# A change to a kernel

A Trainium2 kernel in raw Bass. Each change is traced through the code before it is run; then its result is given, and at the end why.

## The inputs

The reference program's inputs, by name, type and shape:

~~~text
x: float32 [4, 512, 512]
ctx_1024: float32 [4, 512, 256]
L0_attn_w_atten: float32 [1536, 512]
L0_attn_w_proj: float32 [512, 512]
L0_xattn_Wq: float32 [128, 256]
L0_xattn_bq: float32 [128]
L0_xattn_Wk: float32 [128, 256]
L0_xattn_bk: float32 [128]
L0_ffn_W_router: float32 [512, 8]
L0_ffn_We_gate: float32 [8, 512, 352]
L0_ffn_We_up: float32 [8, 512, 352]
L0_ffn_We_down: float32 [8, 352, 512]
L0_ffn_Ws_gate: float32 [512, 704]
L0_ffn_Ws_up: float32 [512, 704]
L0_ffn_Ws_down: float32 [704, 512]
~~~

## The kernel

This version passes the check below. Parts that the changes do not touch are left out, as marked.

~~~python
from contextlib import ExitStack
import numpy as np
import concourse.bass as bass
from concourse import mybir
P = 128
F32 = mybir.dt.float32
F32R = mybir.dt.float32r
I32 = mybir.dt.int32
ALU = mybir.AluOpType
ACT = mybir.ActivationFunctionType
AX_X = mybir.AxisListType.X
BATCHES, TOKENS, DIM = 4, 512, 512
CTX = 256
HEADS, HDIM = 16, 32
EXPERTS, EDIM = 8, 352
SHARED = 2
SLOTS = EXPERTS + SHARED
TT = TOKENS // P
TILES = BATCHES * TT
CC = DIM // P
GROUPS = HEADS * HDIM // P
GH = P // HDIM
STEPS = GROUPS * TT
LEAST = 2
ROUTED_TILES = 2 * TILES + 2 * (EXPERTS - 2)
SLOT_COLS = ROUTED_TILES + 2
GU_SIZE, D_SIZE = SLOTS * 2 * DIM * EDIM, SLOTS * EDIM * DIM
EXP_LAG, DIVIDE_LAG, TURN_LAG, WEIGH_LAG = 1, 2, 3, 4
HCHUNKS = [(f * P, min(P, EDIM - f * P)) for f in range((EDIM + P - 1) // P)]
NF = len(HCHUNKS)
EPS = 1e-5
SCALE = float(HDIM) ** -0.5
MASKED = -1e30
LOWEST = -3e38
def build(nc, x, ctxT, waT, wpT, wqT, wkT, bq, bk, wr, we, cosT, sinT, out):
    with ExitStack() as stack:
        def sb(name, shape, dt=F32):
            return stack.enter_context(nc.sbuf_tensor(name, shape, dt))
        def sem(name):
            return stack.enter_context(nc.semaphore(name))
        acc = sb("acc", [P, TILES, DIM])
        ident = sb("ident", [P, P])
# ... lines 43 to 46 left out
        xn3_d = nc.dram_tensor("xn3_d", [BATCHES * TOKENS, DIM], F32).ap()
        y_d = nc.dram_tensor("y_d", [ROUTED_TILES * P, DIM], F32).ap()
        attention = stack.enter_context(ExitStack())
        def sb(name, shape, dt=F32):
            return attention.enter_context(nc.sbuf_tensor(name, shape, dt))
# ... lines 52 to 60 left out
        v_sb = sb("v_sb", [P, TT, DIM])
        qs = sb("qs", [3 * HDIM, 2, GH, TOKENS], F32R)
        ks = sb("ks", [3 * HDIM, 2, GH, TOKENS], F32R)
        assert WEIGH_LAG == TT
        probs = [sb(f"probs{i}", [P, GH, (i + 1) * P]) for i in range(TT)]
        probsT = [sb(f"probsT{i}", [P, GH, (TT - 1 + i) * P]) for i in range(2)]
        mx = sb("mx", [P, 2, GH])
        nb = sb("nb", [P, 2, GH])
        sums = sb("sums", [P, 2, GH])
        rsum = sb("rsum", [P, 2, GH])
        ctx_sb = sb("ctx_sb", [P, CTX // P, TOKENS])
        wp_sb = sb("wp_sb", [P, CC, DIM])
        wq_sb = sb("wq_sb", [P, CTX // P, P])
        wk_sb = sb("wk_sb", [P, CTX // P, P])
        wr_sb = sb("wr_sb", [P, CC, EXPERTS])
        bias_sb = sb("bias_sb", [P, 2])
        iota8 = sb("iota8", [P, TT, EXPERTS])
        stats = sb("stats", [P, TT, 6])
        mv = sb("mv", [P, TT, 2])
# ... lines 80 to 83 left out
        yT = sb("yT", [P, GROUPS, TOKENS])
# ... lines 85 to 98 left out
        def sb(name, shape, dt=F32):
            return stack.enter_context(nc.sbuf_tensor(name, shape, dt))
# ... lines 101 to 131 left out
        G_BANK, U_BANK, HT_BANK, Y_BANK, COUNT_BANK = 0, 1, 2, 5, 7
# ... lines 133 to 144 left out
        both = sb("both", [P, TILES, EXPERTS])
        tots = sb("tots", [P, TILES, EXPERTS])
        before = sb("before", [P, TILES + 1, EXPERTS])
# ... lines 148 to 159 left out
        ps = stack.enter_context(nc.psum_tensor("ps", [P, 8, 512], F32))
        S_BANK, T_BANK, O_BANK, QK_BANK, X_BANK = 0, 2, 4, 5, 6
        PROJ_BANKS = (S_BANK, S_BANK + 1, X_BANK, X_BANK + 1)
        NEXT_BANK = QK_BANK
        V_BANKS = (O_BANK, T_BANK, T_BANK + 1, O_BANK)
        VALUES = {3 * t + at: (t, chunks) for t in range(TT) for at, chunks in enumerate(((0, 1), (2,), (3,)))}
        VALUE_COPIES = {3 * t + 3: t for t in range(TT)}
        QK_PLACES = {0: (0, (0, 1)), 1: (0, (2, 3)), 3: (1, (0, 1)), 4: (1, (2, 3))}
        ROPE_PLACES = {2: (0, (0,)), 4: (0, (1,)), 5: (1, (0,)), 7: (1, (1,))}
        CTX_QK = {1: 0, 2: 1}
        LN2_TURNS = {4: (0,), 5: (1,), 7: (2,), 8: (3,)}
        ENERGIES = {10: (0,), 11: (1,), 20: (2,), 21: (3,)}
        E_MAX, E_EXP, E_DIVIDE, E_TURN, E_COPY = 1, 2, 4, 5, 7
        MIXES = {28 + TT * t + c: (t, c) for t in range(TT) for c in range(TT)}
        MIX_ADDS = {28 + TT * t + TT: (t,) for t in range(TT)}
# ... lines 175 to 179 left out
        ROUTES = {56 + t: t for t in range(TT)}
        ROUTE, END_ROUTE = 64, 60
        CROSS_PLACES = END_ROUTE + 2
        NEXT_STATS = {22: (0, 1), 23: (2, 3)}
        NEXT_VARIANCE = 24
        NEXT_SCALES = {26: 0, 27: 1, 29: 2, 30: 3}
        NEXT_TURNS = {40: 0, 42: 1, 44: 2, 46: 3}
        NEXT_QK = 48
        PROJECTIONS = {64 + (GROUPS - 1) * t + g: (t, g) for t in range(TT) for g in range(GROUPS - 1)}
        SPLIT_PLACES = (56, 60, 64, 68, 72, 76)
        CONSTS, LANE_PART = 7, 4
        SHARED_PLACES = 1 + 3 * TILES
        NEXT_SPLIT = 15
        ROUTE_PLACE = CROSS_PLACES // 2 - 1
        BOTH_PLACE, COUNT_PLACE, SUM_PLACE, EXPERT_PLACE, SLOT_PLACE, LANE_PLACE = 33, 34, 35, 36, 37, 38
        TABLE_PLACE = LANE_PLACE + 2 * TILES // LANE_PART
        LAG = 2
        def shared_step(place):
            return divmod(place - 1, 3)
        def second_ln(b):
            return b * 3 - 1
        def next_ln(b):
            return 1 if isinstance(b, int) and b == 0 else b * 3
        def third_ln(b, last):
            return b * 3 if last else b * 3 + 1
        def route_place(p):
            return END_ROUTE if isinstance(p, int) and p == BATCHES - 1 else ROUTE
        END_LN = 3 * BATCHES - 2
        def queries_keys(place, b, last, table):
            group, at = divmod(place, STEPS)
            if at in table and group + 1 < GROUPS:
                yield (b, group + 1) + table[at]
            if place - NEXT_QK in table and not last:
                yield (b + 1, 0) + table[place - NEXT_QK]
        x_loaded = sem("x_loaded")
        wa_loaded = sem("wa_loaded")
        tables_loaded = sem("tables_loaded")
        w_loaded = sem("w_loaded")
# ... lines 218 to 229 left out
        qk_used = sem("qk_used")
        rope_link = sem("rope_link")
        rope_sine = sem("rope_sine")
        rope_done = sem("rope_done")
        stacked = sem("stacked")
        s_mm = sem("s_mm")
        s_masked = sem("s_masked")
        nb_done = sem("nb_done")
        exp_done = sem("exp_done")
        rsum_done = sem("rsum_done")
        p_ready = sem("p_ready")
        pT_mm = sem("pT_mm")
        pT_done = sem("pT_done")
        pv_mm = sem("pv_mm")
        yT_done = sem("yT_done")
        proj_mm = sem("proj_mm")
        proj_added = sem("proj_added")
        qk2_mm = sem("qk2_mm")
        qk2_done = sem("qk2_done")
        e_mm = sem("e_mm")
# ... lines 250 to 283 left out
        waited = sem("waited")
        def pass_wait(eng):
            eng.nop().then_inc(waited, 1)
        W_LOADS = 7
        STACK = 2 * 3 * GH * 16
        ROUTER_LINKS = 19
        ROPE_LINKS = 4
        def weight_chunks(gu, d):
            return ([gu[:, i:i + 2, :] for i in range(0, 2 * CC, 2)] +
                    [d[:, 0:NF - 1, :], d[0:HCHUNKS[-1][1], NF - 1, :]])
        WC = CC + 2
        RAW = 3 * 16
        def block_range(eng, e):
            lo = eng.value_load(first_i[0:1, bass.ds(e, 1)], min_val=0, max_val=ROUTED_TILES - LEAST)
            hi = eng.value_load(first_i[0:1, bass.ds(e + 1, 1)], min_val=LEAST, max_val=ROUTED_TILES)
            return lo, hi
# ... lines 300 to 303 left out
        NCTX = CTX // P
        block = stack.enter_context(nc.Block())
        @block.sync
        def _(sp):
            sp.dma_start(acc[:, 0:TT, :], x_v[0]).then_inc(x_loaded, 16)
            def load_context(p):
                sp.wait_ge(xn3_stored, p * 16 + 1)
                sp.dma_start(ctx_sb[:], ctx_v[:, bass.ds(p * NCTX, NCTX), :]).then_inc(ctx_loaded, 16)
            def stack_heads(b, g):
                for i, (stacks, parts) in enumerate(((qs, (rope_b, rope_b, rope_a)), (ks, (rope_b, rope_a, rope_b)))):
                    sp.wait_ge(rope_done, b * (2 * GROUPS) + (2 * g + i + 1))
                    for j, part in enumerate(parts):
                        for h in range(GH):
                            sp.dma_start(stacks[j * HDIM:(j + 1) * HDIM, g % 2, h, :].bitcast(F32),
                                         part[i][h * HDIM:(h + 1) * HDIM, :]).then_inc(stacked, 16)
            def store_xn3(p, ln):
                sp.wait_ge(ln_xn, ln * TT + TT)
                sp.dma_start(xn3_v[:, bass.ds(p * TT, TT), :], xn[:]).then_inc(xn3_stored, 16)
# ... lines 322 to 336 left out
            def load_weights(s):
                if not isinstance(s, int) or s:
                    sp.wait_ge(lo_made, s * WC)
                f0, fn = HCHUNKS[-1]
                sp.dma_start(gu_raw[:], gu_v[:, bass.ds(s * (2 * CC), 2 * CC), :]).then_inc(raw_loaded, 16)
                sp.dma_start(d_raw[:, 0:NF - 1, :], d_v[bass.ds(s * EDIM, (NF - 1) * P), :]
                             .rearrange("(f p) n -> p f n", p=P)).then_inc(raw_loaded, 16)
                sp.dma_start(d_raw[0:fn, NF - 1, :], d_v[bass.ds(s * EDIM + f0, fn), :]).then_inc(raw_loaded, 16)
            def beside(b, p, last=False):
                if p is not None:
                    load_context(p)
                for g in range(1, GROUPS):
                    stack_heads(b, g)
                if last:
                    load_weights(0)
                if p is not None:
                    store_xn3(p, third_ln(b, last))
                if not last:
                    stack_heads(b + 1, 0)
# ... lines 356 to 359 left out
            def load_tokens(j):
                t = j % TILES
                if j:
                    sp.wait_ge(shared.x_turned, j)
                sp.dma_start(shared.x[:], xn3_v[:, t, :]).then_inc(shared.x_loaded, 16)
            BEFORE_LAST = 9
# ... lines 366 to 377 left out
            def store_tiles(e):
                lo, hi = block_range(sp, e)
                with sp.Fori(lo, hi) as j:
                    sp.wait_ge(routed.y_out, j + 2)
                    sp.dma_start(y_d[bass.ds(j * P, P), :], y_sb[:]).then_inc(y_stored, 16)
# ... lines 383 to 405 left out
        def _(pool):
# ... lines 407 to 417 left out
            def root(ln):
                pool.wait_ge(ln_var, ln + 1)
                nc.gpsimd.tensor_tensor(rstd[:], veps[:], power[:], ALU.pow).then_inc(ln_rstd, 1)
            def rotate(b, g):
                for i in range(2):
                    e = b * (2 * GROUPS) + (2 * g + i)
                    low, high = rope_a[i], rope_b[i]
                    pool.wait_ge(rope_link, e * ROPE_LINKS + 1)
                    nc.gpsimd.tensor_tensor(low[:], low[:], sin_sb[:], ALU.mult).then_inc(rope_sine, 1)
                    pool.wait_ge(rope_link, e * ROPE_LINKS + 4)
                    nc.gpsimd.tensor_tensor(low[:].bitcast(F32R), low[:], high[:], ALU.subtract).then_inc(rope_done, 1)
            def beside(b, last=False):
                if not isinstance(b, int) or b:
                    root(second_ln(b))
                rotate(b, 1)
                rotate(b, 2)
                if not last:
                    root(next_ln(b))
                rotate(b, 3)
                if not isinstance(b, int) or b:
                    root(third_ln(b, last))
                if not last:
                    rotate(b + 1, 0)
# ... lines 441 to 466 left out
            def gather(j):
                nc.gpsimd.tensor_copy(table_cur[:], table[:, bass.ds(j, 1)]).then_inc(cur_copied, 1)
                pool.wait_ge(cur_copied, j + 1)
                pass_wait(pool)
                pool.indirect_dma_start(out=routed.x[:], out_offset=None, in_=xn3_d,
                                        in_offset=bass.IndirectOffsetOnAxis(ap=table_cur[:, 0:1], axis=0))\
                    .then_inc(routed.x_loaded, 16)
            gather(0)
            total = pool.value_load(first_i[0:1, EXPERTS:EXPERTS + 1], min_val=EXPERTS * LEAST, max_val=ROUTED_TILES)
            with pool.Fori(0, total) as j:
                pool.wait_ge(routed.x_turned, j + 1)
                pass_wait(pool)
                gather(j + 1)
            pool.wait_ge(y_all, 1)
# ... lines 481 to 488 left out
        def _(act):
            def copy_turned(dst, ln, tiles, banks=(X_BANK, X_BANK + 1)):
                for t in tiles:
                    act.wait_ge(ln_tr, ln * TT + t + 1)
                    nc.scalar.copy(dst[:, :, t * P:(t + 1) * P],
                                   ps[:, banks[t % 2], :].rearrange("p (c n) -> p c n", c=CC)).then_inc(ln_xnT, 1)
            def exponentials(b, n, h):
                w = (n % TT + 1) * P
                if h == 0:
                    act.wait_ge(nb_done, b * STEPS + n + 1)
                pr = probs[n % TT][:, h, 0:w]
                nc.scalar.activation(pr, pr, ACT.Exp, bias=nb[:, n % 2, h:h + 1], scale=SCALE,
                                     accum_out=sums[:, n % 2, h:h + 1]).then_inc(exp_done, 1)
            def copy_probsT(b, n, h):
                w = (n % TT + 1) * P
                if n >= 2 and h == 0:
                    act.wait_ge(pv_mm, b * STEPS + n - 1)
                act.wait_ge(pT_mm, b * HEADS * TT + GH * n + h + 1)
                nc.scalar.copy(probsT[n % 2][:, h, 0:w], ps[:, T_BANK + h % 2, 0:w]).then_inc(pT_done, 1)
            def copy_yT(b, n):
                if n % TT == TT - 1:
                    act.wait_ge(pv_mm, b * STEPS + n + 1)
                    nc.scalar.copy(yT[:, n // TT, :], ps[:, O_BANK, :]).then_inc(yT_done, 1)
            def cross(p, ln2, ln3, place):
                if place - 1 in CTX_QK:
                    i = CTX_QK[place - 1]
                    act.wait_ge(qk2_mm, p * 2 + i + 1)
                    nc.scalar.activation((q2, k2)[i][:], ps[:, X_BANK + i, :], ACT.Identity, bias=bias_sb[:, i:i + 1],
                                         scale=1.0).then_inc(qk2_done, 1)
                copy_turned(xn_xT, ln2, LN2_TURNS.get(place - 1, ()))
                for t in ENERGIES.get(place - E_EXP, ()):
                    act.wait_ge(e_nb, p * TT + t + 1)
                    nc.scalar.activation(att[:, t % 2, :], ps[:, X_BANK + t % 2, :], ACT.Exp, bias=a_nb[:, t:t + 1],
                                         scale=1.0, accum_out=a_sums[:, t:t + 1]).then_inc(e_exp, 1)
                for t in ENERGIES.get(place - E_COPY, ()):
                    act.wait_ge(aT_mm, p * TT + t + 1)
                    nc.scalar.copy(attT[:, :, t * P:(t + 1) * P],
                                   ps[:, X_BANK + t % 2, :].rearrange("p (c n) -> p c n", c=TT)).then_inc(aT_done, 1)
                copy_turned(xn_xT, ln3, LN3_TURNS.get(place - 1, ()))
                if place == route_place(p):
                    act.wait_ge(r_shift, p + 1)
                    nc.scalar.activation(r_sc[:], r_t[:], ACT.Exp).then_inc(r_exp, 1)
            def high_part(n, buf, i):
                src, dst = weight_chunks(gu_raw, d_raw)[i], weight_chunks(gu_hi[buf], d_hi[buf])[i]
                nc.scalar.copy(dst, src).then_inc(hi_made, 1)
            def copy_values(b, place):
                if place in VALUE_COPIES:
                    t = VALUE_COPIES[place]
                    act.wait_ge(v_mm, b * TT + t + 1)
                    nc.scalar.copy(v_sb[:, t, :], ps[:, V_BANKS[t], :]).then_inc(v_done, 1)
            def attend(b, p, last=False):
                if p is None:
                    for place in range(STEPS):
                        copy_values(b, place)
                for r in range(STEPS + WEIGH_LAG):
                    for h in range(GH):
                        if 0 <= r - EXP_LAG < STEPS:
                            exponentials(b, r - EXP_LAG, h)
                        if 0 <= r - TURN_LAG < STEPS:
                            copy_probsT(b, r - TURN_LAG, h)
                        place = GH * r + h
                        if p is not None:
                            copy_values(b, place)
                        if p is not None:
                            cross(p, second_ln(b), third_ln(b, last), place)
                        if place - 1 in NEXT_TURNS and not last:
                            act.wait_ge(qk_mm, b * (2 * GROUPS) + 2 * GROUPS)
                            copy_turned(xnT, next_ln(b), (NEXT_TURNS[place - 1],), (NEXT_BANK, NEXT_BANK))
                        if place in SPLIT_PLACES and last:
                            if place == SPLIT_PLACES[0]:
                                act.wait_ge(raw_loaded, RAW)
                                act.wait_ge(stacked, BATCHES * GROUPS * STACK)
                            high_part(0, 0, SPLIT_PLACES.index(place))
                    if 0 <= r - WEIGH_LAG < STEPS:
                        copy_yT(b, r - WEIGH_LAG)
            copy_turned(xnT, 0, range(TT))
            attend(0, None)
            act.wait_ge(w_loaded, 16 * W_LOADS)
            with act.Fori(1, BATCHES - 1) as b:
                attend(b, b - 1)
            attend(BATCHES - 1, BATCHES - 2, last=True)
            def split(n, buf):
                act.wait_ge(raw_loaded, n * RAW + RAW)
                for i in range(WC):
                    high_part(n, buf, i)
            def turn(path, j):
                act.wait_ge(path.x_turned, j + 1)
                nc.scalar.copy(path.xT_hi[:], ps[:, path.xT_bank, :].rearrange("p (c n) -> p c n", c=CC))\
                    .then_inc(path.xT_hi_done, 1)
            def silu(path, j):
                act.wait_ge(path.gu_mm, j + 1)
                nc.scalar.activation(sg[:], ps[:, G_BANK, 0:EDIM], ACT.Silu).then_inc(path.sg_done, 1)
            def hidden_high(path, j):
                act.wait_ge(path.hT_mm, j + 1)
                nc.scalar.copy(h_hi[:], ps[:, HT_BANK, 0:NF * P].rearrange("p (f n) -> p f n", f=NF))\
                    .then_inc(path.h_hi_done, 1)
            def put_routed(j):
                act.wait_ge(routed.y_mm, j + 1)
                act.wait_ge(y_stored, j * 16 + 16)
                nc.scalar.copy(y_sb[:], ps[:, Y_BANK, :]).then_inc(routed.y_out, 1)
            turn(shared, 0)
            for place in range(SHARED_PLACES):
# ... lines 591 to 598 left out
                if place - NEXT_SPLIT in range(WC):
                    if place == NEXT_SPLIT:
                        act.wait_ge(raw_loaded, 2 * RAW)
                    high_part(1, 1, place - NEXT_SPLIT)
            hidden_high(shared, TILES - 1)
            turn(routed, 0)
            act.wait_ge(slots_ready, 2)
            for e in range(EXPERTS):
                lo, hi = block_range(act, e)
# ... lines 608 to 614 left out
                if e == 0:
                    act.wait_ge(shared.y_mm, TILES)
                split(e + 2, e % 2)
                with act.Fori(lo + 1, hi) as j:
# ... lines 619 to 631 left out
        def _(pe):
            pe.wait_ge(consts, 3)
            def turn_tile(ln, t, src, bank):
                for c in range(CC):
                    last = nc.tensor.transpose(ps[:, bank, c * P:(c + 1) * P], src[:, t, c * P:(c + 1) * P], ident[:])
                last.then_inc(ln_tr, 1)
            def turn_ln(ln, tiles, src, free):
                for t in tiles:
                    pe.wait_ge(ln_xn, ln * TT + t + 1)
                    if t < 2:
                        pe.wait_ge(free[t][0], free[t][1])
                    else:
                        pe.wait_ge(ln_xnT, ln * TT + t - 1)
                    turn_tile(ln, t, src, X_BANK + t % 2)
            def turn_next(b, t):
                ln = next_ln(b)
                pe.wait_ge(ln_xn, ln * TT + t + 1)
                if t == 0:
                    pe.wait_ge(qk_used, b * (2 * GROUPS) + 2 * GROUPS)
                else:
                    pe.wait_ge(ln_xnT, ln * TT + t)
                turn_tile(ln, t, xn1, NEXT_BANK)
            def project_qk(b, g, i, chunks):
                e = 2 * g + i
                if chunks[0] == 0 and (not isinstance(b, int) or b or e):
                    pe.wait_ge(qk_used, b * (2 * GROUPS) + e)
                for c in chunks:
                    col = i * DIM + g * P
                    last = nc.tensor.matmul(ps[:, QK_BANK, :], wa_sb[:, c, col:col + P], xnT[:, c, :],
                                            start=(c == 0), stop=(c == CC - 1))
                if CC - 1 in chunks:
                    last.then_inc(qk_mm, 1)
            def scores(b, n, h):
                g, i = divmod(n, TT)
                w = max((i + 1) * P, 2 * P)
                if h == 0:
                    pe.wait_ge(stacked, b * (GROUPS * STACK) + (g + 1) * STACK)
                if n or h >= 2:
                    pe.wait_ge(s_masked, b * HEADS * TT + GH * n + h - 1)
                nc.tensor.matmul(ps[:, S_BANK + h % 2, 0:w], qs[:, g % 2, h, i * P:(i + 1) * P],
                                 ks[:, g % 2, h, 0:w],
                                 start=True, stop=True).then_inc(s_mm, 1)
            def turn_probs(b, n, h):
                pe.wait_ge(p_ready, b * HEADS * TT + GH * n + h + 1)
                if n or h >= 2:
                    pe.wait_ge(pT_done, b * HEADS * TT + GH * n + h - 1)
                for j in range(n % TT + 1):
                    last = nc.tensor.transpose(ps[:, T_BANK + h % 2, j * P:(j + 1) * P],
                                               probs[n % TT][:, h, j * P:(j + 1) * P], ident[:])
                last.then_inc(pT_mm, 1)
            def weigh(b, n, j):
                g, i = divmod(n, TT)
                if j == 0:
                    pe.wait_ge(pT_done, b * HEADS * TT + GH * n + GH)
                    if i == 0 and g >= 1:
                        pe.wait_ge(yT_done, b * GROUPS + g)
                for h in range(GH):
                    last = nc.tensor.matmul(ps[h * HDIM:(h + 1) * HDIM, O_BANK, i * P:(i + 1) * P],
                                            v_sb[:, j, g * P + h * HDIM:g * P + (h + 1) * HDIM],
                                            probsT[n % 2][:, h, j * P:(j + 1) * P],
                                            start=(j == 0), stop=(j == i), skip_group_check=True)
                if j == i:
                    last.then_inc(pv_mm, 1)
            def project_out(b, t, g):
                out_mm = nc.tensor.matmul(ps[:, PROJ_BANKS[t], :], yT[:, g, t * P:(t + 1) * P], wp_sb[:, g, :],
                                          start=(g == 0), stop=(g == GROUPS - 1))
                if g == GROUPS - 1:
                    out_mm.then_inc(proj_mm, 1)
            def project_last(p):
                pe.wait_ge(yT_done, p * GROUPS + GROUPS)
                for t in range(TT):
                    project_out(p, t, GROUPS - 1)
            def cross(p, ln2, ln3, place):
                if place in CTX_QK:
                    i = CTX_QK[place]
                    w = (wq_sb, wk_sb)[i]
                    pe.wait_ge(ctx_loaded, p * 16 + 16)
                    pe.wait_ge(proj_added, p * TT + TT)
                    for c in range(NCTX):
                        last = nc.tensor.matmul(ps[:, X_BANK + i, :], w[:, c, :], ctx_sb[:, c, :],
                                                start=(c == 0), stop=(c == NCTX - 1))
                    last.then_inc(qk2_mm, 1)
                turn_ln(ln2, LN2_TURNS.get(place, ()), xn, [(qk2_done, p * 2 + 1), (qk2_done, p * 2 + 2)])
                for t in ENERGIES.get(place, ()):
                    if t < 2:
                        pe.wait_ge(ln_xnT, ln2 * TT + TT)
                    else:
                        pe.wait_ge(aT_done, p * TT + t - 1)
                    nc.tensor.matmul(ps[:, X_BANK + t % 2, :], q2[:, t * P:(t + 1) * P], k2[:], start=True, stop=True)\
                        .then_inc(e_mm, 1)
                for t in ENERGIES.get(place - E_TURN, ()):
                    pe.wait_ge(a_ready, p * TT + t + 1)
                    for c in range(TT):
                        last = nc.tensor.transpose(ps[:, X_BANK + t % 2, c * P:(c + 1) * P],
                                                   att[:, t % 2, c * P:(c + 1) * P], ident[:])
                    last.then_inc(aT_mm, 1)
                if place in MIXES:
                    t, c = MIXES[place]
                    if c == 0 and t < 2:
                        pe.wait_ge(aT_done, p * TT + TT)
                    elif c == 0:
                        pe.wait_ge(xm_added, p * TT + t - 1)
                    mix = nc.tensor.matmul(ps[:, X_BANK + t % 2, :], xn_xT[:, c, t * P:(t + 1) * P], attT[:, c, :],
                                           start=(c == 0), stop=(c == TT - 1))
                    if c == TT - 1:
                        mix.then_inc(xm_mm, 1)
                turn_ln(ln3, LN3_TURNS.get(place, ()), xn, [(xm_added, p * TT + TT - 1), (xm_added, p * TT + TT)])
                if place in ROUTES:
                    t = ROUTES[place]
                    pe.wait_ge(ln_xnT, ln3 * TT + TT)
                    for c in range(CC):
                        last = nc.tensor.matmul(ps[:, X_BANK, t * EXPERTS:(t + 1) * EXPERTS],
                                                xn_xT[:, c, t * P:(t + 1) * P], wr_sb[:, c, :],
                                                start=(c == 0), stop=(c == CC - 1))
                    if t == TT - 1:
                        last.then_inc(r_mm, 1)
            def values(b, place):
                if place in VALUES:
                    t, chunks = VALUES[place]
                    if place == 3 * (TT - 1):
                        pe.wait_ge(v_done, b * TT + 1)
                    for c in chunks:
                        v = nc.tensor.matmul(ps[:, V_BANKS[t], :], xnT[:, c, t * P:(t + 1) * P],
                                             wa_sb[:, c, 2 * DIM:3 * DIM], start=(c == 0), stop=(c == CC - 1))
                    if CC - 1 in chunks:
                        v.then_inc(v_mm, 1)
            def attend(b, p, last=False):
                if p is None:
                    pe.wait_ge(ln_xnT, TT)
                else:
                    project_last(p)
                if p is None:
                    for place in range(STEPS):
                        values(b, place)
                for r in range(STEPS + WEIGH_LAG):
                    if r == 0 and p is not None:
                        pe.wait_ge(proj_added, p * TT + 2)
                    if r == TURN_LAG:
                        pe.wait_ge(v_done, b * TT + (TT - 1))
                    if r == WEIGH_LAG:
                        pe.wait_ge(v_done, b * TT + TT)
                    for h in range(GH):
                        if r < STEPS:
                            scores(b, r, h)
                        if 0 <= r - WEIGH_LAG < STEPS and h <= (r - WEIGH_LAG) % TT:
                            weigh(b, r - WEIGH_LAG, h)
                        if 0 <= r - TURN_LAG < STEPS:
                            turn_probs(b, r - TURN_LAG, h)
                        place = GH * r + h
                        if p is not None:
                            values(b, place)
                        if place in PROJECTIONS:
                            t, g = PROJECTIONS[place]
                            if g == 0 and t == 0:
                                if p is None:
                                    pe.wait_ge(w_loaded, 16 * W_LOADS)
                                pe.wait_ge(s_masked, b * (HEADS * TT) + HEADS * TT)
                                pe.wait_ge(yT_done, b * GROUPS + (GROUPS - 1))
                            if g == 0 and t == 2 and p is not None:
                                pe.wait_ge(r_shift, p + 1)
                                pe.wait_ge(ln_xnT, third_ln(b, last) * TT + TT)
                            project_out(b, t, g)
                        if place == NEXT_QK and not last:
                            pe.wait_ge(ln_xnT, next_ln(b) * TT + TT)
                        for what in queries_keys(place, b, last, QK_PLACES):
                            project_qk(*what)
                        if p is not None:
                            cross(p, second_ln(b), third_ln(b, last), place)
                        if place in NEXT_TURNS and not last:
                            turn_next(b, NEXT_TURNS[place])
# ... lines 802 to 812 left out
            def turn(path, j):
                pe.wait_ge(path.x_loaded, j * 16 + 16)
                for c in range(CC):
                    last = nc.tensor.transpose(ps[:, path.xT_bank, c * P:(c + 1) * P], path.x[:, c * P:(c + 1) * P], ident[:])
                last.then_inc(path.x_turned, 1)
            def gate_up(path, j, buf, chunks=range(CC)):
                if chunks[0] == 0:
                    pe.wait_ge(path.xT_done, j + 1)
                for c in chunks:
                    for i, (xT, w) in enumerate(((path.xT_hi, gu_hi[buf]), (path.xT_hi, gu_lo[buf]), (path.xT_lo, gu_hi[buf]))):
                        for m, bank in enumerate((G_BANK, U_BANK)):
                            last = nc.tensor.matmul(ps[:, bank, 0:EDIM], xT[:, c, :], w[:, m * CC + c, :],
                                                    start=(c == 0 and i == 0), stop=(c == CC - 1 and i == 2))
                if chunks[-1] == CC - 1:
                    last.then_inc(path.gu_mm, 1)
            def down(path, j, buf):
                pe.wait_ge(path.hT_done, j + 1)
                for f, (f0, fn) in enumerate(HCHUNKS):
                    for i, (h, w) in enumerate(((h_hi, d_hi[buf]), (h_hi, d_lo[buf]), (h_lo, d_hi[buf]))):
                        last = nc.tensor.matmul(ps[:, Y_BANK, :], h[0:fn, f, :], w[0:fn, f, :],
                                                start=(f == 0 and i == 0), stop=(f == NF - 1 and i == 2))
                last.then_inc(path.y_mm, 1)
            def turn_hidden(path, j):
                pe.wait_ge(path.h_done, j + 1)
                for f in range(NF):
                    last = nc.tensor.transpose(ps[:, HT_BANK, f * P:(f + 1) * P], hidden[:, f * P:(f + 1) * P], ident[:])
                last.then_inc(path.hT_mm, 1)
# ... lines 840 to 913 left out
        def _(dve):
# ... lines 915 to 917 left out
            def tile_stats(b, ln, t):
                nc.vector.bn_stats(stats[:, t, :], acc[:, bass.ds(b * TT + t, 1), :]
                                   .rearrange("p o d -> p (o d)")).then_inc(ln_stats, 1)
            def variances(ln):
                per = 2 * TT
                dve.wait_ge(ln_stats, ln * per + TT)
                pass_wait(dve)
                for t in range(TT):
                    nc.vector.bn_aggr(mv[:, t, :], stats[:, t, :]).then_inc(ln_stats, 1)
                dve.wait_ge(ln_stats, ln * per + per)
                nc.vector.tensor_scalar(veps[:], mv[:, :, 1], EPS, None, ALU.add).then_inc(ln_var, 1)
            def scale(dst, b, ln, t):
                if t == 0:
                    if not isinstance(ln, int) or ln:
                        dve.wait_ge(ln_tr, ln * TT)
                    dve.wait_ge(ln_rstd, ln + 1)
                nc.vector.tensor_scalar(dst[:, t, :], acc[:, bass.ds(b * TT + t, 1), :]
                                        .rearrange("p o d -> p (o d)"), mv[:, t, 0:1], rstd[:, t:t + 1],
                                        ALU.subtract, ALU.mult).then_inc(ln_xn, 1)
            swap = [i ^ 1 for i in range(32)]
            def rope(b, g, i, steps):
# ... lines 939 to 941 left out
                if 0 in steps:
                    if not isinstance(b, int) or b or g:
                        dve.wait_ge(stacked, b * (GROUPS * STACK) + g * STACK)
                    dve.wait_ge(qk_mm, b * (2 * GROUPS) + e + 1)
                    pass_wait(dve)
                    nc.vector.stream_shuffle(low[:], raw, swap).then_inc(rope_link, 1)
                    nc.vector.tensor_tensor(high[:], raw, cos_sb[:], ALU.mult).then_inc(rope_link, 1)
                    dve.wait_ge(rope_link, links + 2)
                    dve.nop().then_inc(qk_used, 1)
# ... lines 951 to 955 left out
            def mask_and_max(b, n, h):
                i = n % TT
                w = (i + 1) * P
                dve.wait_ge(s_mm, b * HEADS * TT + GH * n + h + 1)
                if n >= WEIGH_LAG:
                    dve.wait_ge(pT_mm, b * HEADS * TT + GH * (n - WEIGH_LAG) + h + 1)
                pass_wait(dve)
                nc.vector.tensor_tensor_reduce(probs[n % TT][:, h, 0:w], ps[:, S_BANK + h % 2, 0:w],
                                               mask[:, TOKENS - w:], 1.0, LOWEST, ALU.add, ALU.max,
                                               mx[:, n % 2, h:h + 1]).then_inc(s_masked, 1)
                if h == GH - 1:
                    dve.wait_ge(s_masked, b * HEADS * TT + GH * n + GH)
                    nc.vector.tensor_scalar(nb[:, n % 2, :], mx[:, n % 2, :], -SCALE, None, ALU.mult).then_inc(nb_done, 1)
            def divide(b, n, h):
                w = (n % TT + 1) * P
                if h == 0:
                    dve.wait_ge(exp_done, b * HEADS * TT + GH * n + GH)
                    nc.vector.reciprocal(rsum[:, n % 2, :], sums[:, n % 2, :]).then_inc(rsum_done, 1)
                    dve.wait_ge(rsum_done, b * STEPS + n + 1)
                pr = probs[n % TT][:, h, 0:w]
                nc.vector.tensor_scalar(pr, pr, rsum[:, n % 2, h:h + 1], None, ALU.mult).then_inc(p_ready, 1)
            def add_to_residual(b, t, bank, ready, added):
                dve.wait_ge(ready, b * TT + t + 1)
                tile = acc[:, bass.ds(b * TT + t, 1), :].rearrange("p o d -> p (o d)")
                nc.vector.tensor_tensor(tile, tile, ps[:, bank, :], ALU.add).then_inc(added, 1)
            def after_projection(p, ln):
                for t in range(TT):
                    add_to_residual(p, t, PROJ_BANKS[t], proj_mm, proj_added)
                    dve.wait_ge(proj_added, p * TT + t + 1)
                    pass_wait(dve)
                    tile_stats(p, ln, t)
                variances(ln)
            def route(b, parts=(0, 1, 2)):
                count = [(0, 4, 11)[parts[0]]]
                def link(ins):
                    count[0] += 1
                    ins.then_inc(r_link, 1)
                    dve.wait_ge(r_link, b * ROUTER_LINKS + count[0])
                def wide(m):
                    return m.unsqueeze(2).to_broadcast([P, TT, EXPERTS])
# ... lines 996 to 1004 left out
                def pick(k, values, scratch):
                    tiles = bass.ds(b * TT, TT)
                    link(nc.vector.tensor_reduce(r_m[:], values, AX_X, ALU.max))
                    link(nc.vector.tensor_copy(weight[:, k, tiles], r_m[:]))
                    link(nc.vector.tensor_tensor(scratch, values, wide(r_m[:]), ALU.is_lt))
                    link(nc.vector.scalar_tensor_tensor(out=scratch, in0=scratch, scalar=float(EXPERTS),
                                                        in1=iota8[:], op0=ALU.mult, op1=ALU.add))
                    link(nc.vector.tensor_reduce(r_m[:], scratch, AX_X, ALU.min))
                    link(nc.vector.tensor_tensor(r_oh[:], iota8[:], wide(r_m[:]), ALU.is_equal))
                    link(nc.vector.tensor_copy(onehot[:, k, tiles, :], r_oh[:]))
# ... lines 1015 to 1021 left out
            def cross(p, ln2, ln3, place):
                if place in LN2_SCALES:
                    if LN2_SCALES[place] == 0:
                        dve.wait_ge(xn3_stored, p * 16 + 1)
                    scale(xn, p, ln2, LN2_SCALES[place])
                for t in ENERGIES.get(place - E_MAX, ()):
                    dve.wait_ge(e_mm, p * TT + t + 1)
                    nc.vector.tensor_reduce(a_mx[:, t:t + 1], ps[:, X_BANK + t % 2, :], AX_X, ALU.max)\
                        .then_inc(e_max, 1)
                    dve.wait_ge(e_max, p * TT + t + 1)
                    nc.vector.tensor_scalar(a_nb[:, t:t + 1], a_mx[:, t:t + 1], -1.0, None, ALU.mult)\
                        .then_inc(e_nb, 1)
                for t in ENERGIES.get(place - E_DIVIDE, ()):
                    dve.wait_ge(e_exp, p * TT + t + 1)
                    nc.vector.reciprocal(a_rsum[:, t:t + 1], a_sums[:, t:t + 1]).then_inc(e_rsum, 1)
                    dve.wait_ge(e_rsum, p * TT + t + 1)
                    nc.vector.tensor_scalar(att[:, t % 2, :], att[:, t % 2, :], a_rsum[:, t:t + 1], None,
                                            ALU.mult).then_inc(a_ready, 1)
                for t in MIX_ADDS.get(place, ()):
                    add_to_residual(p, t, X_BANK + t % 2, xm_mm, xm_added)
                if place in LN3_STATS:
                    dve.wait_ge(xm_added, p * TT + LN3_STATS[place] + 1)
                    pass_wait(dve)
                    tile_stats(p, ln3, LN3_STATS[place])
                if place == LN3_VARIANCE:
                    variances(ln3)
                if place in LN3_SCALES:
                    scale(xn, p, ln3, LN3_SCALES[place])
                if place == route_place(p):
                    route(p)
            def low_part(n, buf, i):
                dve.wait_ge(hi_made, n * WC + (i + 1))
                src, high, dst = (weight_chunks(gu, d)[i] for gu, d in
                                  ((gu_raw, d_raw), (gu_hi[buf], d_hi[buf]), (gu_lo[buf], d_lo[buf])))
                nc.vector.tensor_tensor(dst, src, high.bitcast(F32), ALU.subtract).then_inc(lo_made, 1)
            def attend(b, p, last=False):
                if p is not None:
                    after_projection(p, second_ln(b))
                for r in range(STEPS + WEIGH_LAG):
                    for h in range(GH):
                        if 0 <= r - DIVIDE_LAG < STEPS:
                            divide(b, r - DIVIDE_LAG, h)
                        if r < STEPS:
                            mask_and_max(b, r, h)
                        place = GH * r + h
                        for what in queries_keys(place, b, last, ROPE_PLACES):
                            rope(*what)
                        if p is not None:
                            cross(p, second_ln(b), third_ln(b, last), place)
                        if not last:
                            for t in NEXT_STATS.get(place, ()):
                                if t == 0 and p is None:
                                    dve.wait_ge(w_loaded, 16 * W_LOADS)
                                    pass_wait(dve)
                                tile_stats(b + 1, next_ln(b), t)
                            if place == NEXT_VARIANCE:
                                variances(next_ln(b))
                            if place in NEXT_SCALES:
                                scale(xn1, b + 1, next_ln(b), NEXT_SCALES[place])
                        if place in SPLIT_PLACES and last:
                            low_part(0, 0, SPLIT_PLACES.index(place))
            for t in range(TT):
                tile_stats(0, 0, t)
            variances(0)
            for t in range(TT):
                scale(xn1, 0, 0, t)
            dve.wait_ge(tables_loaded, 32)
            for i in range(2):
                rope(0, 0, i, range(2))
            attend(0, None)
            with dve.Fori(1, BATCHES - 1) as b:
# ... lines 1093 to 1099 left out
            def link(ins):
                count[0] += 1
                ins.then_inc(d_link, 1)
                dve.wait_ge(d_link, count[0])
            within = ps[:, COUNT_BANK, 0:P].rearrange("p (t e) -> p t e", e=EXPERTS)
            def add_choices():
                dve.wait_ge(xn3_stored, 16 * BATCHES + 1)
                nc.vector.tensor_tensor(both[:], onehot[:, 0], onehot[:, 1], ALU.add).then_inc(both_done, 1)
                link(nc.vector.memset(before[:, 0, :], 0.0))
                link(nc.vector.memset(first[:, 0:1], 0.0))
# ... lines 1110 to 1121 left out
            def place_experts():
                link(nc.vector.tensor_tensor(more[:], before[:, TILES, :].unsqueeze(2)
                                             .to_broadcast([P, EXPERTS, TILES - LEAST]), steps[:], ALU.is_gt))
                link(nc.vector.tensor_reduce(nblk[:], more[:], AX_X, ALU.add))
                link(nc.vector.tensor_scalar(nblk[:], nblk[:], float(LEAST), None, ALU.add))
                for e in range(EXPERTS):
                    link(nc.vector.tensor_tensor(first[:, e + 1:e + 2], first[:, e:e + 1], nblk[:, e:e + 1], ALU.add))
                link(nc.vector.tensor_copy(first_i[:], first[:]))
                link(nc.vector.tensor_scalar(first_row[:], first[:, 0:EXPERTS], float(P), None, ALU.mult))
# ... lines 1131 to 1144 left out
            def mark_columns(k):
                part = in_column[:, k * TILES:(k + 1) * TILES, :]
                link(nc.vector.tensor_tensor(part, column_f[:, k * TILES:(k + 1) * TILES].unsqueeze(2)
                                             .to_broadcast([P, TILES, SLOT_COLS]),
                                             columns[:].unsqueeze(1).to_broadcast([P, TILES, SLOT_COLS]), ALU.is_equal))
                nc.vector.tensor_tensor(part, part.bitcast(F32), tok[:].unsqueeze(2).to_broadcast([P, TILES, SLOT_COLS]),
                                        ALU.mult).then_inc(columns_made, 1)
            def mark_lanes(part):
                at = slice(part * LANE_PART, (part + 1) * LANE_PART)
                nc.vector.tensor_tensor(in_lane[:, at, :], lane_f[:, at].unsqueeze(2).to_broadcast([P, LANE_PART, P]),
                                        lanes[:].unsqueeze(1).to_broadcast([P, LANE_PART, P]),
                                        ALU.is_equal).then_inc(lanes_made, 1)
            def turn(path, j):
                dve.wait_ge(path.xT_hi_done, j + 1)
                nc.vector.tensor_tensor(path.xT_lo[:], ps[:, path.xT_bank, :].rearrange("p (c n) -> p c n", c=CC),
                                        path.xT_hi[:].bitcast(F32), ALU.subtract).then_inc(path.xT_done, 1)
            def gate_by_up(path, j):
                dve.wait_ge(path.sg_done, j + 1)
                nc.vector.tensor_tensor(hidden[:, 0:EDIM], sg[:], ps[:, U_BANK, 0:EDIM], ALU.mult).then_inc(path.h_done, 1)
            def hidden_low(path, j):
                dve.wait_ge(path.h_hi_done, j + 1)
                nc.vector.tensor_tensor(h_lo[:], ps[:, HT_BANK, 0:NF * P].rearrange("p (f n) -> p f n", f=NF),
                                        h_hi[:].bitcast(F32), ALU.subtract).then_inc(path.hT_done, 1)
            def add_shared(j):
                dve.wait_ge(shared.y_mm, j + 1)
                if j >= TILES:
                    dve.wait_ge(shared.y_out, j - TILES + 2)
                nc.vector.tensor_tensor(acc[:, j % TILES, :], acc[:, j % TILES, :], ps[:, Y_BANK, :], ALU.add)\
                    .then_inc(shared.y_out, 1)
# ... lines 1174 to 1255 left out
def rope_tables():
    theta = (1.0 / np.float32(10000.0) ** (np.arange(0, HDIM, 2, dtype=np.float32) / np.float32(HDIM))).astype(np.float32)
    angle = np.outer(np.arange(TOKENS, dtype=np.float32), theta).astype(np.float32)
    by_feature = np.repeat(np.arange(HDIM // 2), 2)
    sign = np.tile(np.array([-1.0, 1.0], np.float32), HDIM // 2)
    cos = np.cos(angle)[:, by_feature].T
    sin = (np.sin(angle)[:, by_feature] * sign).T
    return (np.ascontiguousarray(np.tile(cos, (GH, 1)), np.float32),
            np.ascontiguousarray(np.tile(sin, (GH, 1)), np.float32))
def kernel(**inputs):
# ... lines 1266 to 1286 left out
    args = [nc.dram_tensor(k, v.shape, mybir.dt.from_np(v.dtype), kind="ExternalInput").ap() for k, v in arrays.items()]
    out = nc.dram_tensor("out", (BATCHES * TOKENS, DIM), F32, kind="ExternalOutput").ap()
# ... lines 1289 to 1292 left out
~~~

## The check

Each version is built for the chip and then run in the instruction-level simulator with its race detector on. The run must end, and the outputs must be finite and agree with the reference within bounds. A version can fail by a data race, a semaphore race, a deadlock, NaN or inf, wrong values, a read of memory that it has not written, or a refusal by the build. The simulator fills memory that was never written with NaN and refuses most reads of bytes that still belong to an earlier tile. The race detector takes semaphore waits and drains, with what follows from them, as order. Queue order serves between TensorE's matmuls and transposes, except in the row-tile case below; on another engine it does not order a compute instruction's write after an earlier compute instruction's read, whatever the distance. It also counts as data races, when nothing orders them, two engines on one PSUM bank and 32-partition quadrant, reads included; two matmuls from different row tiles of one tiling mode into one bank and quadrant; and two Pool instructions in which different Q7 cores both read or both write the same 16 partitions, the cores being counted from each operand's start partition. A wait on an engine's compute instruction covers its earlier compute instructions. Most reads of SBUF or PSUM bytes last written under another tensor's name are refused, padding included.

## Change 1, to the kernel above

~~~diff
--- before.py
+++ after.py
@@ -25,7 +25,7 @@
 ROUTED_TILES = 2 * TILES + 2 * (EXPERTS - 2)
 SLOT_COLS = ROUTED_TILES + 2
 GU_SIZE, D_SIZE = SLOTS * 2 * DIM * EDIM, SLOTS * EDIM * DIM
-EXP_LAG, DIVIDE_LAG, TURN_LAG, WEIGH_LAG = 1, 2, 3, 4
+EXP_LAG, INVERT_LAG, TURN_LAG, WEIGH_LAG = 1, 2, 3, 4
 HCHUNKS = [(f * P, min(P, EDIM - f * P)) for f in range((EDIM + P - 1) // P)]
 NF = len(HCHUNKS)
 EPS = 1e-5
@@ -67,7 +67,7 @@
         mx = sb("mx", [P, 2, GH])
         nb = sb("nb", [P, 2, GH])
         sums = sb("sums", [P, 2, GH])
-        rsum = sb("rsum", [P, 2, GH])
+        inverse = sb("inverse", [P, TT, P])
         ctx_sb = sb("ctx_sb", [P, CTX // P, TOKENS])
         wp_sb = sb("wp_sb", [P, CC, DIM])
         wq_sb = sb("wq_sb", [P, CTX // P, P])
@@ -205,6 +205,10 @@
         def route_place(p):
             return END_ROUTE if isinstance(p, int) and p == BATCHES - 1 else ROUTE
         END_LN = 3 * BATCHES - 2
+        INVERSE_COLS = [slice(TOKENS - P, TOKENS)] * (TT - 1) + [slice(TOKENS - 2 * P, TOKENS - P)]
+        def turned_inverses(r):
+            n = r - TURN_LAG
+            return ([n - 1] if 0 < n <= STEPS and n % TT == 0 else []) + ([n] if 0 <= n < STEPS and n % TT < TT - 1 else [])
         def queries_keys(place, b, last, table):
             group, at = divmod(place, STEPS)
             if at in table and group + 1 < GROUPS:
@@ -236,8 +240,9 @@
         s_masked = sem("s_masked")
         nb_done = sem("nb_done")
         exp_done = sem("exp_done")
-        rsum_done = sem("rsum_done")
-        p_ready = sem("p_ready")
+        inverted = sem("inverted")
+        inverse_mm = sem("inverse_mm")
+        inverse_done = sem("inverse_done")
         pT_mm = sem("pT_mm")
         pT_done = sem("pT_done")
         pv_mm = sem("pv_mm")
@@ -505,10 +510,13 @@
                     act.wait_ge(pv_mm, b * STEPS + n - 1)
                 act.wait_ge(pT_mm, b * HEADS * TT + GH * n + h + 1)
                 nc.scalar.copy(probsT[n % 2][:, h, 0:w], ps[:, T_BANK + h % 2, 0:w]).then_inc(pT_done, 1)
-            def copy_yT(b, n):
-                if n % TT == TT - 1:
-                    act.wait_ge(pv_mm, b * STEPS + n + 1)
-                    nc.scalar.copy(yT[:, n // TT, :], ps[:, O_BANK, :]).then_inc(yT_done, 1)
+            def copy_inverse(b, n):
+                g, i = divmod(n, TT)
+                if n == 0 and (not isinstance(b, int) or b):
+                    act.wait_ge(proj_mm, b * TT)
+                act.wait_ge(inverse_mm, b * STEPS + n + 1)
+                nc.scalar.copy(yT[:, g, i * P:(i + 1) * P], ps[:, T_BANK, INVERSE_COLS[i]])\
+                    .then_inc(inverse_done, 1)
             def cross(p, ln2, ln3, place):
                 if place - 1 in CTX_QK:
                     i = CTX_QK[place - 1]
@@ -546,6 +554,9 @@
                             exponentials(b, r - EXP_LAG, h)
                         if 0 <= r - TURN_LAG < STEPS:
                             copy_probsT(b, r - TURN_LAG, h)
+                        if h == 0:
+                            for n in turned_inverses(r):
+                                copy_inverse(b, n)
                         place = GH * r + h
                         if p is not None:
                             copy_values(b, place)
@@ -559,8 +570,6 @@
                                 act.wait_ge(raw_loaded, RAW)
                                 act.wait_ge(stacked, BATCHES * GROUPS * STACK)
                             high_part(0, 0, SPLIT_PLACES.index(place))
-                    if 0 <= r - WEIGH_LAG < STEPS:
-                        copy_yT(b, r - WEIGH_LAG)
             copy_turned(xnT, 0, range(TT))
             attend(0, None)
             act.wait_ge(w_loaded, 16 * W_LOADS)
@@ -672,13 +681,21 @@
                                  ks[:, g % 2, h, 0:w],
                                  start=True, stop=True).then_inc(s_mm, 1)
             def turn_probs(b, n, h):
-                pe.wait_ge(p_ready, b * HEADS * TT + GH * n + h + 1)
+                pe.wait_ge(exp_done, b * HEADS * TT + GH * n + h + 1)
                 if n or h >= 2:
                     pe.wait_ge(pT_done, b * HEADS * TT + GH * n + h - 1)
+                if h == 2:
+                    pe.wait_ge(inverse_done, b * STEPS + n + (n % TT < TT - 1))
                 for j in range(n % TT + 1):
                     last = nc.tensor.transpose(ps[:, T_BANK + h % 2, j * P:(j + 1) * P],
                                                probs[n % TT][:, h, j * P:(j + 1) * P], ident[:])
                 last.then_inc(pT_mm, 1)
+            def turn_inverse(b, n, turned):
+                pe.wait_ge(inverted, b * STEPS + n + 1)
+                if turned:
+                    pe.wait_ge(pT_done, b * HEADS * TT + GH * turned - 1 + (turned == STEPS))
+                nc.tensor.transpose(ps[:, T_BANK, INVERSE_COLS[n % TT]], inverse[:, n % TT, :], ident[:])\
+                    .then_inc(inverse_mm, 1)
             def weigh(b, n, j):
                 g, i = divmod(n, TT)
                 if j == 0:
@@ -775,6 +792,9 @@
                             scores(b, r, h)
                         if 0 <= r - WEIGH_LAG < STEPS and h <= (r - WEIGH_LAG) % TT:
                             weigh(b, r - WEIGH_LAG, h)
+                        if h == 0:
+                            for n in turned_inverses(r):
+                                turn_inverse(b, n, r - TURN_LAG)
                         if 0 <= r - TURN_LAG < STEPS:
                             turn_probs(b, r - TURN_LAG, h)
                         place = GH * r + h
@@ -966,14 +986,19 @@
                 if h == GH - 1:
                     dve.wait_ge(s_masked, b * HEADS * TT + GH * n + GH)
                     nc.vector.tensor_scalar(nb[:, n % 2, :], mx[:, n % 2, :], -SCALE, None, ALU.mult).then_inc(nb_done, 1)
-            def divide(b, n, h):
-                w = (n % TT + 1) * P
-                if h == 0:
-                    dve.wait_ge(exp_done, b * HEADS * TT + GH * n + GH)
-                    nc.vector.reciprocal(rsum[:, n % 2, :], sums[:, n % 2, :]).then_inc(rsum_done, 1)
-                    dve.wait_ge(rsum_done, b * STEPS + n + 1)
-                pr = probs[n % TT][:, h, 0:w]
-                nc.vector.tensor_scalar(pr, pr, rsum[:, n % 2, h:h + 1], None, ALU.mult).then_inc(p_ready, 1)
+            def invert(b, n):
+                dve.wait_ge(exp_done, b * HEADS * TT + GH * n + GH)
+                if not isinstance(b, int) or b or n >= TT:
+                    dve.wait_ge(inverse_mm, b * STEPS + n - TT + 1)
+                pass_wait(dve)
+                nc.vector.reciprocal(inverse[:, n % TT, :].rearrange("p (h d) -> p h d", h=GH),
+                                     sums[:, n % 2, :].unsqueeze(2).to_broadcast([P, GH, HDIM])).then_inc(inverted, 1)
+            def normalise(b, g):
+                dve.wait_ge(pv_mm, b * STEPS + g * TT + TT)
+                dve.wait_ge(inverse_done, b * STEPS + g * TT + TT)
+                pass_wait(dve)
+                nc.vector.tensor_tensor(yT[:, g, :], ps[:, O_BANK, :], yT[:, g, :], ALU.mult)\
+                    .then_inc(yT_done, 1)
             def add_to_residual(b, t, bank, ready, added):
                 dve.wait_ge(ready, b * TT + t + 1)
                 tile = acc[:, bass.ds(b * TT + t, 1), :].rearrange("p o d -> p (o d)")
@@ -1059,8 +1084,8 @@
                     after_projection(p, second_ln(b))
                 for r in range(STEPS + WEIGH_LAG):
                     for h in range(GH):
-                        if 0 <= r - DIVIDE_LAG < STEPS:
-                            divide(b, r - DIVIDE_LAG, h)
+                        if h == 0 and 0 <= r - INVERT_LAG < STEPS:
+                            invert(b, r - INVERT_LAG)
                         if r < STEPS:
                             mask_and_max(b, r, h)
                         place = GH * r + h
@@ -1080,6 +1105,8 @@
                                 scale(xn1, b + 1, next_ln(b), NEXT_SCALES[place])
                         if place in SPLIT_PLACES and last:
                             low_part(0, 0, SPLIT_PLACES.index(place))
+                    if r - WEIGH_LAG >= 0 and (r - WEIGH_LAG) % TT == TT - 1:
+                        normalise(b, (r - WEIGH_LAG) // TT)
             for t in range(TT):
                 tile_stats(0, 0, t)
             variances(0)
~~~

### Trace

1. Hunks in order.
- Constants: `DIVIDE_LAG` becomes `INVERT_LAG`, still 2.
- SBUF: `rsum` (32 B per partition) goes and `inverse` [P, 4, 128] F32 (2048 B) comes.
- `INVERSE_COLS` and `turned_inverses(r)` are added.
- Semaphores: `rsum_done` and `p_ready` go; `inverted`, `inverse_mm` and `inverse_done` come.
- ACT: `copy_yT` goes; `copy_inverse` copies PSUM bank 2 to `yT` and is called at h == 0.
- PE: `turn_probs` waits on `exp_done` and, at h == 2, on `inverse_done`; `turn_inverse` is added, writing bank 2.
- DVE: `divide` goes; `invert` writes `inverse`, and `normalise` reads O_BANK (4) and `yT` and writes `yT`.

2. Schedule of `turned_inverses`, with n = r-3. r=3,4,5 give [0],[1],[2]. r=6 gives []. r=7 gives [3,4]. r=8 gives [5]. r=10 gives [], r=11 gives [7,8], r=18 gives [] and r=19 gives [15]. Each of 0..15 appears once, ascending, so `inverse_mm` and `inverse_done` gain 16 per batch. PE and ACT call the same function, so the counts match.

3. Columns in bank 2. `turn_probs` fills 0:w, with w = 128, 256, 384, 512. Inverses with i = 0,1,2 use 384:512, beyond w ≤ 384. Inverse 3 is turned at r=7 beside step 4, whose w is 128. It uses 256:384 while inverse 4 uses 384:512. No live columns are overlaid within a step.

4. Can PE write bank 2 while ACT reads it? At r=7 the wait is `pT_done` ≥ 16-1 = 15, which is copy (3,2), the last even-h reader. At r=4 it is 3, copy (0,2). At r=19 it is 63+1 = 64. The earlier inverse read is covered by the previous step's h == 2 wait on `inverse_done`: n=2 waits for 3, and n=3 waits for 3 because no inverse is turned there. Inside r=7, PE issues inverses 3 and 4 and then turn (4,0). ACT first waits on `pT_mm` for (4,0), which covers the earlier PE writes, and then reads. The next PE write to bank 2 is turn (4,2), which waits for `inverse_done` ≥ 5 and `pT_done` ≥ 17. Closed in both directions.

5. First trip of a batch, turned = 0, has no `pT_done` wait. Bank 2 was last used by `values` t=1. `if r == TURN_LAG: pe.wait_ge(v_done, b * TT + (TT - 1))` precedes `turn_inverse` and covers ACT's copies of t = 0,1,2. For b ≥ 1, `values` itself writes bank 2 at place 3. PE has passed `project_last`, which waits for `yT_done` 4b; DVE's `normalise` had waited for `inverse_done` 4g+4, so inverse 15 had been read. Closed.

6. Who writes `inverse` before PE reads it? `invert(n)` writes all 4·32 = 128 columns from `sums[:, n % 2, :]` broadcast, and PE waits on `inverted` n+1. Reuse: `inverse_mm` ≥ 16b+n-3 is exactly the turn of n-4. For b=0, n<4 nothing was there before. At b=1, n=0 the wait is 13, and at n=3 it is 16. All are in the past.

7. Waits lost with `divide`: does `sums` or `nb` reuse still hold? `invert(n-2)` sits at step n, h == 0, before the masks of step n, and waits for all four exps of n-2, so writing `nb` n%2 is safe. That exp had waited on `nb_done` of n-2, so the read of `mx` n%2 by the `nb` instruction is complete before `mx` is overwritten. ACT's exp n overwrites `sums` n%2 after `nb_done` n+1, a DVE instruction later than the reciprocal of n-2; the wait covers it. At a batch start, `after_projection` waits on `proj_mm`, behind all of the earlier batch.

8. `probs` reuse. DVE no longer touches `probs` after the mask. PE reads after `exp_done` 4n+h+1, which is the exp of exactly that (n,h). The mask of n waits on `pT_mm` for (n-4,h), which follows that exp. For n<4 of a later batch, `proj_mm` orders it. Closed.

9. The wait on `pv_mm` left ACT with `copy_yT`. `copy_probsT` for n=0,1 of batch b ≥ 1 has no `pv_mm` wait of its own, while weighs 14 and 15 of the earlier batch read `probsT`. It does wait on `pT_mm` from this batch. That PE transpose is later than those weighs, and a wait covers the engine's earlier instructions. `v_sb` is covered likewise by `v_mm`.

10. `yT` reuse. ACT writes `yT[:, 0, 0:128]` at n=0 after `proj_mm` ≥ 4b, the four g=3 projections of the earlier batch, which are also PE's last reads of `yT`. Those projections followed `yT_done`, so DVE's access is ordered as well. Mid-batch, projections with g ≤ 2 wait for `yT_done` 4b+3 and touch bytes ACT has finished with; group 3 is separate. `normalise(g)` waits for `inverse_done` 4g+4, so every column is written under the name `yT`. After it, PE waits on `yT_done`.

11. O_BANK. DVE reads bank 4 after `pv_mm` 4g+4. The next group's first weigh waits for `yT_done` b*4+g, now raised by DVE. `values` of the next batch writes bank 4 after `project_last`. ACT's copy of that bank follows `v_mm`, hence follows DVE's read. No two engines meet there.

12. Legality. `normalise` has one PSUM input and one SBUF input, starting at partition 0, with an SBUF output. The DVE page allows at most one PSUM tensor input. The transpose is fp32 with a 128-column output inside one bank. `start` effects in bank 2 touch only written bits, as the Trainium skill's PSUM page states, and every writer there while inverses are live is a transpose that overwrites.

13. Values. `inverse` is [token, h*32+d], so its transpose is [h*32+d, token], the row layout of `weigh`'s output `h * HDIM`. Column block i matches the token block. Unnormalised sum times 1/sum equals the former result up to rounding. The exp is taken relative to the row maximum and the diagonal is kept, so sums are at least about 1.

14. Deadlock at r=7: DVE stops at the end of r=7 for `pv_mm` 4 and `inverse_done` 4. PE reaches weigh (3,3) at h == 3, needing `s_masked` of (7,1), issued earlier by DVE. `turn_inverse` 3 and 4 need `inverted` 5, from DVE at r=6. ACT's copies stand at r=7, h == 0, needing turn (4,0), which PE issues before its `cross`. PE's mix at place 28 needs ACT's place 28, which follows those copies and needs nothing later. At r=11, place 46 needs ACT's place 45, itself behind turn (8,1), already issued. At r=15, DVE's normalise 2 precedes place 64's wait for `yT_done` 3. At r=19, inverse 15 needs `pT_done` 64, from ACT at r=18, and DVE then ends. No cycle appears.

15. Space. Growth is 2016 B per partition. The total cannot be formed because many allocations are left out. The visible and inferable buffers are large, so a refusal cannot be ruled out. Later tensors that overlay the attention area shift relative to `yT` and others after `inverse`; their waits are left out.

16. Weighing: every printed access closes. The riskiest is `turn_inverse` into bank 2 beside ACT's reads, closed by `pT_done` 4·turned-1 and the h == 2 wait on `inverse_done`. What remains is SBUF space and overlays on unprinted lines. The forecast is a pass.

Verdict before the run: it passes the check (chance of passing: 83 in 100).

### Result

The version passed the check. It also gave the right result on a Trainium2 chip.

## Why change 1 passed

A near version failed with a data race:

~~~text
PsumBankConflict: PSUM bank conflict (core 0): Activation READ(ps) and the earlier PE WRITE(ps) both use PSUM bank 2, partitions 0-31, and nothing orders them: the earlier instruction is PE instruction #63 and engine Activation is only synchronized with PE instructions through #62.
Prior Instruction I-3108 :  PE Matmult wait:S[inverted]>=1 out=[dt.float32@ps_set+1408:[[4096, 128], [1, 128]]] in=[dt.float32@ident_set:[[128, 128], [1, 128]], dt.float32@inverse_set:[[512, 128], [1, 128]]] start_tensor_calc=True stop_tensor_calc=True is_transpose=True tile_size=(128, 128) tile_position=(0, 0)  update:S[inverse_mm]++1
[cut]
~~~

From that version to this one:

~~~diff
--- before.py
+++ after.py
@@ -691,8 +691,8 @@
                                                probs[n % TT][:, h, j * P:(j + 1) * P], ident[:])
                 last.then_inc(pT_mm, 1)
-            def turn_inverse(b, n):
+            def turn_inverse(b, n, turned):
                 pe.wait_ge(inverted, b * STEPS + n + 1)
-                if n == STEPS - 1:
-                    pe.wait_ge(pT_done, (b + 1) * HEADS * TT)
+                if turned:
+                    pe.wait_ge(pT_done, b * HEADS * TT + GH * turned - 1 + (turned == STEPS))
                 nc.tensor.transpose(ps[:, T_BANK, INVERSE_COLS[n % TT]], inverse[:, n % TT, :], ident[:])\
                     .then_inc(inverse_mm, 1)
@@ -793,9 +793,9 @@
                         if 0 <= r - WEIGH_LAG < STEPS and h <= (r - WEIGH_LAG) % TT:
                             weigh(b, r - WEIGH_LAG, h)
+                        if h == 0:
+                            for n in turned_inverses(r):
+                                turn_inverse(b, n, r - TURN_LAG)
                         if 0 <= r - TURN_LAG < STEPS:
                             turn_probs(b, r - TURN_LAG, h)
-                        if h == 0:
-                            for n in turned_inverses(r):
-                                turn_inverse(b, n)
                         place = GH * r + h
                         if p is not None:
~~~

The easiest place to break is bank 2, which `turn_inverse` writes while ACT copies turned probabilities from it.

In the near version `turn_probs(b, n, 0)` came first and `turn_inverse` after it. ACT's wait on `pT_mm` therefore did not cover the inverse transpose. The message shows this: the PE write at `ps_set+1408` is bank 2, column 384, with `wait:S[inverted]>=1`, so batch 0, n = 0. It is PE #63, and ACT is synchronized only through #62. The ACT read is likely `copy_probsT(0, 0, 0)`, since the message does not print it.

Now `turn_inverse` is issued before `turn_probs(b, n, 0)`, so ACT's wait on that transpose's `pT_mm` covers both writes. The move puts the inverse ahead of the wait for `pT_done` 4n-1 inside `turn_probs`. The new wait `GH * turned - 1` supplies the same count: 3 at r=4, 15 at r=7. In the other direction, the h == 2 wait on `inverse_done` holds PE until ACT has read the inverse.

The rule is in the check and the message: two engines on one bank and quadrant need an order, even with disjoint columns. The PSUM page of the Trainium skill measures such collisions as errors on trn2. The near version on a chip: not run.

The trace in hindsight. The forecast was right. Step 4 decided it: "ACT first waits on `pT_mm` for (4,0), which covers the earlier PE writes" is the order the near version lacked. Its counts recount correctly: `pT_done` 3, 15 and 64 at r=4, 7 and 19, then `inverse_done` 5 and `pT_done` 17 before turn (4,2). Step 12 names the wrong page: the limit of one PSUM tensor input for a VectorE instruction is stated on the PSUM page, not on the DVE page. Step 15 rested on left-out lines: growth is 2048 - 32 = 2016 B, but neither the total nor the waits of the overlaid tensors could be checked. The pass settles that the build fits and that the race detector found no fault there; the chip run gave the right result.

To carry over. When a second kind of write is added to a PSUM bank and quadrant that another engine reads, check that the reader's semaphore wait is on the new write or on a compute instruction its engine issued after it, or that the new write itself waits for the reader, or that other semaphore waits or drains, with what follows from them, order the two. If the write is moved ahead of an existing wait, check that it carries an equivalent wait for the earlier reads.
